# A change to a kernel

A Trainium2 kernel in Tile for eight cores. Each change is traced through the code before it is run; then its result is given, and at the end why.

## The inputs

From the reference program:

~~~python
kernel_name = 'mk_xattn_ffn_d1_seqx_r4_236a9b'
~~~

The reference program's inputs, by name, type and shape, before any split over the cores:

~~~text
x: bfloat16 [2, 1024, 256]
ctx_1024: bfloat16 [2, 154, 256]
L0_xattn_Wq: bfloat16 [256, 256]
L0_xattn_Wkv: bfloat16 [256, 512]
L0_xattn_Wout: bfloat16 [256, 256]
L0_xattn_bout: bfloat16 [256]
L0_ffn_Wg: bfloat16 [256, 8]
L0_ffn_W1: bfloat16 [8, 256, 512]
L0_ffn_W2: bfloat16 [8, 512, 256]
~~~

## The kernel

This version passes the check below.

~~~python
import numpy as np
import concourse.bass as bass
from concourse import mybir
BF = mybir.dt.bfloat16
F32 = mybir.dt.float32
F16 = mybir.dt.float16
ALU = mybir.AluOpType
ACTF = mybir.ActivationFunctionType
AX = mybir.AxisListType
RG = [list(range(8))]
def input_shard_spec():
    return {
        "ctx_1024": ("core_a", None, None),
        "L0_xattn_Wq": (None, ("core_b", "hbm")),
    }
def _consts():
    p = np.arange(128)
    f = np.zeros((128, 260), np.float32)
    f[:, 0:128] = np.eye(128)
    tab = [0.0, 2.0**-22, 2.0**-18, 2.0**-15, 2.0**-12, 2.0**-10, 2.0**-8, 2.0**-7, 1 / 64.0, 1 / 32.0]
    tab += [3 * k / 64.0 for k in range(1, 22)]
    tab += [127 / 128.0]
    tab = np.array(sorted(tab))
    assert len(tab) == 32
    wid = np.append(tab[1:], 1.0) - tab
    f[:, 128:160] = tab
    f[:, 160:192] = np.diff(tab, prepend=0.0)
    f[:, 192:224] = np.diff(wid, prepend=0.0)
    f[:, 224:256] = np.arange(32) / 32.0
    f[p, 256 + p // 32] = 1.0
    b = np.zeros((128, 565), np.float32)
    tri = BIG * (p[:, None] <= p[None, :])
    b[:, 0:128] = np.eye(128)
    b[:, 128:256] = tri
    b[:, 256:282] = BIG
    b[:, 282:308] = tri[:, 0:26]
    b[:, 308:436] = 1.0
    b[:, 436:564] = -1e30 * (p[:, None] < p[None, :])
    b[16::32, 564] = KROW
    return f, b
NC, NX = 154, 1024
HQ = 512
BIG = 1e38
KROW = 64.0
SAFE = 64.0
def kernel(tc, ins, outs):
    nc = tc.nc
    import ml_dtypes
    cf, cb = _consts()
    x, ctx = ins["x"], ins["ctx_1024"]
    Wq, Wkv, Wout, bout = ins["L0_xattn_Wq"], ins["L0_xattn_Wkv"], ins["L0_xattn_Wout"], ins["L0_xattn_bout"]
    Wg, W1, W2 = ins["L0_ffn_Wg"], ins["L0_ffn_W1"], ins["L0_ffn_W2"]
    out = outs[0]
    cf_d = nc.inline_tensor(cf, name="cf_d")
    cb_d = nc.inline_tensor(cb.astype(ml_dtypes.bfloat16), name="cb_d")
    ci_d = nc.inline_tensor(np.eye(128).astype(np.float16), name="ci_d")
    PE, ACT, DVE = mybir.EngineType.PE, mybir.EngineType.Activation, mybir.EngineType.DVE
    with tc.sbuf_pool(name="w", bufs=1) as wp, tc.sbuf_pool(name="wk", bufs=2) as wk, \
            tc.psum_pool(name="ps", bufs=1) as pp:
        pid_s = nc.sync.partition_id()
        nc.scalar.preload_act_table_set("natural_log_exp_and_others")
        cbt = wp.tile([128, 565], BF, name="cbt")
        identh = wp.tile([128, 128], F16, name="identh")
        cx = wp.tile([77, 2, 256], BF, name="cx")
        wq0 = wp.tile([128, 2, 64], BF, name="wq0")
        wkv0 = wp.tile([128, 2, 2, 64], BF, name="wkv0")
        xb = wp.tile([128, 8, 256], BF, name="xb")
        nc.scalar.dma_start(out=cx[:], in_=ctx[0].rearrange("(j p) d -> p j d", p=77))
        nc.scalar.dma_start(out=cbt[:], in_=cb_d[:, :])
        nc.scalar.dma_start(out=identh[:], in_=ci_d[:, :])
        nc.scalar.dma_start(out=wq0[:], in_=Wq.rearrange("(c p) n -> p c n", p=128))
        won = wp.tile([128, 2, 256], BF, name="won")
        nc.scalar.dma_start(out=won[:], in_=Wout.rearrange("(c p) n -> p c n", p=128))
        wgb = wp.tile([128, 2, 8], BF, name="wgb")
        nc.scalar.dma_start(out=wgb[:], in_=Wg.rearrange("(c p) n -> p c n", p=128))
        goff = (pid_s % 4) * 64
        for t0, t1 in ((0, 2), (2, 4), (4, 8)):
            nc.sync.dma_start(
                out=xb[:, t0:t1, :],
                in_=x[bass.ds(pid_s // 4, 1), 128 * t0:128 * t1, :].rearrange("o (t p) d -> p (o t) d", p=128))
            if t1 == 4:
                for s_ in range(2):
                    nc.sync.dma_start(out=wkv0[:, :, s_, :],
                                      in_=Wkv[:, bass.ds(goff + 256 * s_, 64)].rearrange("(c p) n -> p c n", p=128))
        ident = cbt[:, 0:128]
        tri = cbt[:, 128:256]
        ones32 = cbt[:, 308:340]
        mask2 = cbt[:, 128:308]
        woT = wp.tile([128, 2, 4, 4, 32], BF, name="woT")
        krow = wp.tile([128, 1], F32, name="krow")
        nc.gpsimd.tensor_copy(krow[:], cbt[:, 564:565])
        wqp = wp.tile([128, 2, 4, 32], F16, name="wqp")
        wkp = wp.tile([128, 2, 4, 32], F16, name="wkp")
        wv = wp.tile([128, 2, 64], F16, name="wv")
        va = wp.tile([128, 10, 4, 32], F16, name="va")
        qz = wp.tile([128, 4, NX], F16, name="qz")
        nc.gpsimd.memset(wqp[:].rearrange("p c h d -> p (c h d)").bitcast(F32), 0.0)
        nc.gpsimd.memset(wkp[:].rearrange("p c h d -> p (c h d)").bitcast(F32), 0.0)
        nc.gpsimd.memset(qz[:].rearrange("p h n -> p (h n)").bitcast(F32)[:, 0:1024], 0.0)
        nc.gpsimd.tensor_copy(wqp[:, :, :, 0:16], wq0[:].rearrange("p c (h d) -> p c h d", h=4))
        nc.gpsimd.tensor_copy(wkp[:, :, :, 0:16], wkv0[:, :, 0, :].rearrange("p c (h d) -> p c h d", h=4))
        nc.gpsimd.tensor_copy(wv[:], wkv0[:, :, 1, :])
        nc.gpsimd.memset(woT[:].rearrange("p c g h d -> p (c g h d)").bitcast(F32), 0.0)
        nc.gpsimd.memset(va[:].rearrange("p c h d -> p (c h d)").bitcast(F32), 0.0)
        nc.gpsimd.memset(qz[:].rearrange("p h n -> p (h n)").bitcast(F32)[:, 1024:2048], 0.0)
        cft = wp.tile([128, 260], F32, name="cft")
        nc.sync.dma_start(out=cft[:], in_=cf_d[:, :])
        identf = cft[:, 0:128]
        wop0 = wp.tile([128, 4, 256], BF, name="wop0")
        wop = wp.tile([128, 4, 264], F16, name="wop")
        nc.gpsimd.memset(wop0[:].rearrange("p g n -> p (g n)").bitcast(F32), 0.0)
        wo_v = Wout.rearrange("(g h d) n -> h d g n", g=4, h=4)
        for h in range(4):
            nc.sync.dma_start(out=wop0[32 * h:32 * h + 16, :, :], in_=wo_v[h])
        bo = wp.tile([128, 256], BF, name="bo")
        nc.sync.dma_start(out=bo[:], in_=bout.rearrange("(o n) -> o n", o=1).broadcast_to([128, 256]))
        xr = wp.tile([128, 2, 256], BF, name="xr")
        for H in range(2):
            for b in range(2):
                nc.sync.dma_start(out=xr[64 * b:64 * b + 64, H, :],
                                  in_=x[b, bass.ds(pid_s * 64 + 512 * H, 64), :])
        w1t = wp.tile([128, 8, 2, 512], BF, name="w1t")
        w2t = wp.tile([128, 8, 4, 256], BF, name="w2t")
        for e in range(0, 8, 2):
            nc.sync.dma_start(out=w1t[:, e:e + 2], in_=W1[e:e + 2].rearrange("e (c p) n -> p e c n", p=128))
        for e in range(0, 8, 2):
            nc.sync.dma_start(out=w2t[:, e:e + 2], in_=W2[e:e + 2].rearrange("e (c p) n -> p e c n", p=128))
        catT = wp.tile([128, 2, NC + NX], F16, name="catT")
        kT = wp.tile([128, 1280], F16, name="kT")
        st = wp.tile([128, 8, 6], F32, name="st")
        mv = wp.tile([128, 8, 2], F32, name="mv")
        rs = wp.tile([128, 8], F32, name="rs")
        xn = wp.tile([128, 8, 256], F16, name="xn")
        epst = wp.tile([128, 1], F32, name="epst")
        xrb = wp.tile([128, 2, 256], F32, name="xrb")
        x1 = wp.tile([128, 2, 256], F32, name="x1")
        xtT = wp.tile([128, 2, 2, 128], BF, name="xtT")
        pr = wp.tile([128, 8, 2], F32, name="pr")
        ones16 = wp.tile([128, 128], F16, name="ones16")
        wgs = wp.tile([128, 2, 2, 8], F16, name="wgs")
        xrl = wp.tile([128, 2, 8], F32, name="xrl")
        nc.gpsimd.tensor_copy(wop[:, :, 0:256], wop0[:])
        nc.gpsimd.tensor_copy(ones16[:], cbt[:, 308:436])
        for H in range(2):
            nc.gpsimd.tensor_tensor(out=xrb[:, H, :], in0=xr[:, H, :], in1=bo[:], op=ALU.add)
        def coll(o, i, **kw):
            with tc.collective(replica_groups=RG, shared_outs=[o], sems=1) as cc:
                (r,) = cc.sems
                inc = cc.remote_dma_broadcast_einops(o, i, remote_sem=r, **kw)
                cc.wait_inc(r, inc, acquire=[o])
        def mtile(name, shape=(128, 512), dt=F32):
            return pp.tile(list(shape), dt, name=name, tag="m", bufs=2)
        def stats(t):
            nc.vector.bn_stats(out=st[:, t, :], in_=xb[:, t, :])
            nc.vector.bn_aggr(out=mv[:, t, :], in_=st[:, t, :])
        def rstd(sl):
            nc.scalar.activation(out=rs[:, sl], in_=mv[:, sl, 1], func=ACTF.Ln, bias=epst[:])
            nc.scalar.activation(out=rs[:, sl], in_=rs[:, sl], func=ACTF.Exp, scale=-0.5)
        def norm(t):
            nc.vector.tensor_scalar(out=xn[:, t, :], in0=xb[:, t, :], scalar1=mv[:, t, 0:1], scalar2=rs[:, t:t + 1],
                                    op0=ALU.subtract, op1=ALU.mult)
        def trans(t, copy):
            pt = mtile("ptx", (128, 2, 2, 128), F16)
            for u in range(2):
                for kc in range(2):
                    nc.tensor.transpose(out=pt[:, kc, u, :], in_=xn[:, t + u, 128 * kc:128 * kc + 128], identity=identh[:])
            copy(out=catT[:, :, NC + 128 * t:NC + 128 * t + 256].rearrange("p c (u k) -> p c u k", u=2), in_=pt[:])
        def proj(w, c0, n, name):
            ps = mtile(name)
            for kc in range(2):
                nc.tensor.matmul(ps[:, 0:n], lhsT=w[:, kc].rearrange("p h d -> p (h d)"),
                                 rhs=catT[:, kc, c0:c0 + n], start=kc == 0, stop=kc == 1)
            return ps
        def vproj(c0, c1):
            ps = mtile("vps")
            for c in range(c0, c1):
                n = min(128, NC + NX - 128 * c)
                for kc in range(2):
                    nc.tensor.matmul(ps[0:n, 64 * (c - c0):64 * (c - c0) + 64], lhsT=catT[:, kc, 128 * c:128 * c + n],
                                     rhs=wv[:, kc, :], start=kc == 0, stop=kc == 1)
            n = min(128, NC + NX - 128 * (c1 - 1))
            nc.vector.tensor_copy(va[0:n, c0:c1, :, 0:16],
                                  ps[0:n, 0:64 * (c1 - c0)].rearrange("p (t h d) -> p t h d", t=c1 - c0, h=4))
        def vcopy(out, in_):
            nc.vector.tensor_copy(out, in_)
        groups = []
        ORDER = [[0, 3, 1, 4, 2], [0, 1, 6, 2, 7, 3, 8, 5, 4]]
        FULL = [[0, 1], [0, 1, 2, 3, 5]]
        for H in range(2):
            q0 = HQ * H
            last = 4 * H + 4
            for ci, c in enumerate(ORDER[H]):
                off = max(0, 128 * (c - 1) - 26 - q0)
                for hp in range(2):
                    groups.append(dict(H=H, c=c, off=off, hp=hp, extra=c == last, n=HQ - off, stop=ci == len(ORDER[H]) - 1))
        Sps, Pt, acc = {}, {}, {}
        def emit_S(k, s=None):
            g = groups[k]
            if s is None:
                s = pp.tile([128, 2, 512], F32, name="s", tag="s", bufs=2)
            Sps[k] = s
            q0 = HQ * g["H"]
            full = g["c"] in FULL[g["H"]]
            parts = [(g["c"], 0, g["n"])]
            if g["extra"]:
                parts.append((g["c"] + 1, 154, 26))
            for c, p0, n in parts:
                for i in range(2):
                    h = g["hp"] + 2 * i
                    r = slice(0, 128) if full else slice(64 * i, 64 * i + 64)
                    nc.tensor.matmul(s[:, i, p0:p0 + n], lhsT=kT[r, 128 * c:128 * c + 128],
                                     rhs=qz[r, h, q0 + HQ - n:q0 + HQ], start=True, stop=True,
                                     tile_position=None if full else (64 * i, 0))
        def emit_exp(k):
            g = groups[k]
            if g["hp"] == 0 and k not in Pt:
                Pt[k] = wk.tile([128, 4, 512], BF, name="P", tag="P", bufs=5)
            P = Pt[k - g["hp"]]
            n = 180 if g["extra"] else g["n"]
            nc.scalar.activation(out=P[:, g["hp"]:4:2, 0:n], in_=Sps[k][:, :, 0:n], func=ACTF.Exp)
            if g["hp"] == 1:
                d = 128 * (g["c"] - 1) - 26 - HQ * g["H"]
                if g["extra"]:
                    nc.vector.tensor_tensor(out=P[:, :, 0:180], in0=P[:, :, 0:180],
                                            in1=mask2.unsqueeze(1).broadcast_to([128, 4, 180]), op=ALU.min)
                elif d >= 0:
                    nc.vector.tensor_tensor(out=P[:, :, 0:128], in0=P[:, :, 0:128],
                                            in1=tri.unsqueeze(1).broadcast_to([128, 4, 128]), op=ALU.min)
                elif d == -26:
                    nc.vector.tensor_tensor(out=P[:, :, 0:102], in0=P[:, :, 0:102],
                                            in1=tri[:, 26:128].unsqueeze(1).broadcast_to([128, 4, 102]), op=ALU.min)
        pvs, sms = {}, {}
        def emit_pv(k):
            g = groups[k]
            H, c, off = g["H"], g["c"], g["off"]
            P = Pt[k - 1]
            if c == 0 and H not in pvs:
                pvs[H] = pp.tile([128, 512], F32, name="pv", tag="pv", bufs=1)
                sms[H] = pp.tile([128, 512], F32, name="sm", tag="sm", bufs=1)
            parts = [(c, off, 0, HQ - off)]
            if g["extra"]:
                parts.append((c + 1, HQ - 26, 154, 26))
            for cc_, o, p0, n in parts:
                for h in range(4):
                    nc.tensor.matmul(pvs[H][32 * h:32 * h + 32, o:o + n], lhsT=va[:, cc_, h, :],
                                     rhs=P[:, h, p0:p0 + n], start=c == 0, stop=g["stop"], tile_position=(0, 32 * h))
        def emit_sum(k):
            g = groups[k]
            H, c, off = g["H"], g["c"], g["off"]
            P = Pt[k - 1]
            parts = [(off, 0, HQ - off)]
            if g["extra"]:
                parts.append((HQ - 26, 154, 26))
            for o, p0, n in parts:
                for h in range(4):
                    nc.tensor.matmul(sms[H][32 * h:32 * h + 32, o:o + n], lhsT=ones32, rhs=P[:, h, p0:p0 + n],
                                     start=c == 0, stop=g["stop"], tile_position=(0, 32 * h))
        oTs, recs, rvs = {}, {}, {}
        def norm_out(H, a, b):
            if H not in oTs:
                oTs[H] = wk.tile([128, 512], F16, name="oT", tag="oT", bufs=2)
                recs[H] = wk.tile([128, 512], F32, name="rec", tag="rec", bufs=2)
            rec, oT = recs[H], oTs[H]
            nc.scalar.activation(out=rec[:, a:b], in_=sms[H][:, a:b], func=ACTF.Ln)
            nc.scalar.activation(out=rec[:, a:b], in_=rec[:, a:b], func=ACTF.Exp, scale=-1.0)
            nc.vector.tensor_tensor(out=oT[:, a:b], in0=pvs[H][:, a:b], in1=rec[:, a:b], op=ALU.mult)
        def exchange(H):
            rv = wp.tile([128, 8, 64], F16, name=f"rv{H}")
            rvs[H] = rv
            coll(rv[:], oTs[H][:].rearrange("p (s f) -> p s f", s=8), rearrange="R p S f -> S p R f")
        D = {}
        def router_weights1():
            cs = mtile("cs")
            for kc in range(2):
                nc.tensor.matmul(cs[:, 0:8], lhsT=onesb, rhs=wgb[:, kc, :], start=kc == 0, stop=kc == 1)
            wgc = wp.tile([128, 2, 8], F32, name="wgc")
            for kc in range(2):
                nc.vector.scalar_tensor_tensor(out=wgc[:, kc, :], in0=cs[:, 0:8], scalar=-1.0 / 256, in1=wgb[:, kc, :],
                                               op0=ALU.mult, op1=ALU.add)
            nc.vector.tensor_copy(wgs[:, :, 0, :], wgc[:])
            nc.vector.tensor_tensor(out=wgs[:, :, 1, :], in0=wgc[:], in1=wgs[:, :, 0, :], op=ALU.subtract)
            tp = mtile("wot", (128, 2, 256), BF)
            for kc in range(2):
                for c in range(2):
                    nc.tensor.transpose(out=tp[:, kc, 128 * c:128 * c + 128], in_=won[:, c, 128 * kc:128 * kc + 128], identity=ident)
            nc.vector.tensor_copy(woT[:, :, :, :, 0:16], tp[:].rearrange("p c (g h d) -> p c g h d", g=4, h=4))
        def router_weights2():
            ww = mtile("ww")
            for g in range(4):
                for kc in range(2):
                    nc.tensor.matmul(ww[:, 16 * g:16 * g + 16], lhsT=woT[:, kc, g].rearrange("p h d -> p (h d)"),
                                     rhs=wgs[:, kc].rearrange("p s e -> p (s e)"), start=kc == 0, stop=kc == 1)
            wws = wp.tile([128, 4, 2, 8], F32, name="wws")
            nc.vector.tensor_copy(wws[:], ww[:, 0:64].rearrange("p (g s e) -> p g s e", g=4, s=2))
            nc.gpsimd.tensor_tensor(out=wop[:, :, 256:264], in0=wws[:, :, 0, :], in1=wws[:, :, 1, :], op=ALU.add)
        def router_residual1():
            xrT = wp.tile([128, 3, 2, 128], BF, name="xrT")
            tp = mtile("xrt", (128, 3, 2, 128), BF)
            for j, src in enumerate((xr[:, 0, :], xr[:, 1, :], bo[:])):
                for kc in range(2):
                    nc.tensor.transpose(out=tp[:, j, kc, :], in_=src[:, 128 * kc:128 * kc + 128], identity=ident)
            nc.vector.tensor_copy(xrT[:], tp[:])
            D["xrT"] = xrT
        def router_residual2():
            xrT = D["xrT"]
            lp = mtile("xrl")
            for H in range(2):
                for i, j in enumerate((H, 2)):
                    for kc in range(2):
                        nc.tensor.matmul(lp[:, 16 * H:16 * H + 16], lhsT=xrT[:, j, kc, :], rhs=wgs[:, kc].rearrange("p s e -> p (s e)"),
                                         start=i + kc == 0, stop=i + kc == 2)
            xl = wp.tile([128, 2, 2, 8], F32, name="xl")
            nc.vector.tensor_copy(xl[:], lp[:, 0:32].rearrange("p (h s e) -> p h s e", h=2, s=2))
            nc.vector.tensor_tensor(out=xrl[:], in0=xl[:, :, 0, :], in1=xl[:, :, 1, :], op=ALU.add)
        def post1(H):
            y = mtile("y")
            for g in range(4):
                for b in range(2):
                    nc.tensor.matmul(y[64 * b:64 * b + 64, 0:264], lhsT=rvs[H][:, 4 * b + g, :], rhs=wop[:, g, :],
                                     start=g == 0, stop=g == 3, tile_position=(0, 64 * b))
            nc.vector.tensor_tensor(out=x1[:, H, :], in0=y[:, 0:256], in1=xrb[:, H, :], op=ALU.add)
            st2 = wk.tile([128, 6], F32, name="st2", tag="st2")
            mv2 = wk.tile([128, 2], F32, name="mv2", tag="mv2")
            nc.vector.bn_stats(out=st2[:], in_=x1[:, H, :])
            lg = wk.tile([128, 8], F32, name="lg", tag="lg")
            nc.vector.tensor_tensor(out=lg[:], in0=y[:, 256:264], in1=xrl[:, H, :], op=ALU.add)
            nc.vector.bn_aggr(out=mv2[:], in_=st2[:])
            mx = wk.tile([128, 1], F32, name="mx", tag="mx")
            nc.vector.tensor_reduce(out=mx[:], in_=lg[:], op=ALU.max, axis=AX.X, negate=True)
            D["mv2", H], D["lg", H], D["mx", H] = mv2, lg, mx
        def post2(H):
            mv2, lg, mx = D["mv2", H], D["lg", H], D["mx", H]
            rs2 = wk.tile([128, 1], F32, name="rs2", tag="rs2")
            nc.scalar.activation(out=rs2[:], in_=mv2[:, 1:2], func=ACTF.Ln, bias=epst[:])
            nc.scalar.activation(out=rs2[:], in_=rs2[:], func=ACTF.Exp, scale=-0.5)
            nb = wk.tile([128, 1], F32, name="nb", tag="nb")
            nc.vector.tensor_tensor(out=nb[:], in0=mx[:], in1=rs2[:], op=ALU.mult)
            D["rs2", H], D["nb", H] = rs2, nb
        def post2b(H):
            lg, rs2, nb = D["lg", H], D["rs2", H], D["nb", H]
            ex = wk.tile([128, 8], F32, name="ex", tag="ex")
            se = wk.tile([128, 1], F32, name="se", tag="se")
            nc.scalar.activation(out=ex[:], in_=lg[:], func=ACTF.Exp, scale=rs2[:], bias=nb[:], accum_out=se[:])
            D["ex", H], D["se", H] = ex, se
        def post3(H):
            ex, se = D["ex", H], D["se", H]
            if H == 0:
                post3b(H)
            nc.vector.reciprocal(out=se[:], in_=se[:])
            nc.vector.tensor_scalar(out=pr[:, :, H], in0=ex[:], scalar1=se[:], scalar2=None, op0=ALU.mult)
            if H == 1:
                post3b(H)
        def post3b(H):
            xt = wk.tile([128, 256], BF, name="xt", tag="xt")
            nc.vector.tensor_scalar(out=xt[:], in0=x1[:, H, :], scalar1=D["mv2", H][:, 0:1], scalar2=D["rs2", H][:],
                                    op0=ALU.subtract, op1=ALU.mult)
            D["xt", H] = xt
        def post4(H):
            tps = mtile("tps", (128, 2, 128), BF)
            for kc in range(2):
                nc.tensor.transpose(out=tps[:, kc, :], in_=D["xt", H][:, 128 * kc:128 * kc + 128], identity=ident)
            nc.vector.tensor_copy(xtT[:, :, H, :], tps[:])
        wnat = wp.tile([128, 8, 4, 32], F16, name="wnat")
        nc.gpsimd.memset(wnat[:].rearrange("p t h d -> p (t h d)").bitcast(F32), 0.0)
        am = wp.tile([128, 3], F32, name="am")
        nmax = wp.tile([128, 8, 4], F32, name="nmax")
        s4 = wp.tile([128, 4], F32, name="s4")
        safe = wp.tile([128, 1], mybir.dt.int32, name="safe")
        def bound1():
            nc.vector.tensor_reduce(out=am[:, 0:1], in_=qs[:], op=ALU.max, axis=AX.X, apply_absolute_value=True)
            nc.vector.tensor_reduce(out=am[:, 1:2], in_=kT[:, 0:NC + NX], op=ALU.max, axis=AX.X, apply_absolute_value=True)
            nc.vector.tensor_tensor(out=am[:, 2:3], in0=am[:, 0:1], in1=am[:, 1:2], op=ALU.mult)
        def bound2():
            bp = mtile("bp")
            nc.tensor.matmul(bp[0:1, 0:4], lhsT=am[:, 2:3], rhs=cft[:, 256:260], start=True, stop=True)
            nc.vector.tensor_scalar(out=s4[0:1, :], in0=bp[0:1, 0:4], scalar1=SAFE, scalar2=None, op0=ALU.is_le)
            nc.vector.tensor_reduce(out=safe[0:1, :], in_=s4[0:1, :], op=ALU.min, axis=AX.X)
        def guard():
            ok = nc.values_load(safe[0:1, 0:1], engines=[PE, ACT, DVE], min_val=0, max_val=1)
            with tc.If(ok == 0):
                sa, sb = Sps[10], Sps[11]
                saf, sbf = sa[:].rearrange("p a n -> p (a n)"), sb[:].rearrange("p a n -> p (a n)")
                for t in range(8):
                    for h in range(4):
                        w = 128 * t + 282
                        for c0 in range(0, w, 512):
                            c1 = min(c0 + 512, w)
                            o = saf[:, c0:c1] if c0 < 1024 else sbf[:, 0:c1 - c0]
                            d0, d1 = max(c0, w - 128), c1
                            nc.tensor.matmul(o, lhsT=qz[:, h, 128 * t:128 * t + 128], rhs=kT[:, c0:c1], start=True, stop=d0 >= d1)
                            if d0 < d1:
                                nc.tensor.matmul(o[:, d0 - c0:d1 - c0], lhsT=ident, rhs=cbt[:, 436 + d0 - w + 128:436 + d1 - w + 128],
                                                 start=False, stop=True)
                        nc.vector.tensor_reduce(out=nmax[:, t, h:h + 1], in_=saf[:, 0:min(w, 1024)], op=ALU.max, axis=AX.X)
                        if w > 1024:
                            nc.vector.tensor_reduce(out=am[:, 0:1], in_=sbf[:, 0:w - 1024], op=ALU.max, axis=AX.X)
                            nc.vector.tensor_tensor(out=nmax[:, t, h:h + 1], in0=nmax[:, t, h:h + 1], in1=am[:, 0:1], op=ALU.max)
                nc.vector.tensor_scalar(out=wnat[:, :, :, 16], in0=nmax[:], scalar1=-1.0 / KROW, scalar2=None, op0=ALU.mult)
                for t in range(8):
                    nc.tensor.matmul(saf[:, 128 * t:128 * t + 128], lhsT=wnat[:, t].rearrange("p h d -> p (h d)"), rhs=identh[:],
                                     start=True, stop=True)
                for H in range(2):
                    nc.vector.tensor_tensor(out=qs[:, HQ * H:HQ * H + HQ], in0=qs[:, HQ * H:HQ * H + HQ],
                                            in1=sa[:, H, :], op=ALU.add)
                    q_spread(H)
                for h in range(4):
                    r = slice(32 * h, 32 * h + 32)
                    for acc in (pvs[0], sms[0]):
                        nc.tensor.matmul(acc[r, :], lhsT=ones32, rhs=Pt[0][:, h, :], start=False, stop=True, tile_position=(0, 32 * h))
                for k in range(10):
                    emit_S(k, (sa, sb)[k % 2])
                    emit_exp(k)
                    if k in (1, 3, 5, 7):
                        emit_pv(k)
                        if k < 7:
                            emit_sum(k)
                emit_S(10, sa)
                emit_S(11, sb)
        onesb = cbt[:, 308:436]
        qs = wp.tile([128, NX], F16, name="qs")
        def q_spread(H):
            for h in range(4):
                r = slice(32 * h, 32 * h + 32)
                nc.vector.tensor_copy(qz[r, h, HQ * H:HQ * H + HQ], qs[r, HQ * H:HQ * H + HQ])
        man = tc.manual_schedule(engines={ACT, PE})
        man.__enter__()
        if True:
            nc.vector.memset(epst[:], 1e-5)
            nc.vector.memset(kT[:, NC + NX:1280], 0.0)
            cps = mtile("cps", (128, 2, 2, 128), BF)
            for j in range(2):
                for kc in range(2):
                    nc.tensor.transpose(out=cps[:, kc, j, 0:77], in_=cx[:, j, 128 * kc:128 * kc + 128], identity=ident[0:77, 0:77])
            nc.scalar.copy(out=catT[:, :, 0:NC].rearrange("p c (j k) -> p c j k", j=2), in_=cps[:, :, :, 0:77])
            stats(0)
            stats(1)
            rstd(slice(0, 2))
            stats(2)
            stats(3)
            rstd(slice(2, 4))
            ps = proj(wkp, 0, NC, "kps")
            nc.scalar.activation(out=kT[:, 0:NC], in_=ps[:, 0:NC], func=ACTF.Identity, bias=krow[:])
            norm(0)
            norm(1)
            trans(0, nc.scalar.copy)
            norm(2)
            norm(3)
            trans(2, nc.scalar.copy)
            for t in range(4, 8):
                stats(t)
            rstd(slice(4, 8))
            ps = mtile("qps")
            for j in range(2):
                for kc in range(2):
                    nc.tensor.matmul(ps[:, 256 * j:256 * j + 256], lhsT=wqp[:, kc].rearrange("p h d -> p (h d)"),
                                     rhs=catT[:, kc, NC + 256 * j:NC + 256 * j + 256], start=kc == 0, stop=kc == 1)
            nc.scalar.mul(out=qs[:, 0:HQ], in_=ps[:], mul=0.25)
            ps = proj(wkp, NC, HQ, "kps")
            nc.scalar.activation(out=kT[:, NC:NC + HQ], in_=ps[:], func=ACTF.Identity, bias=krow[:])
            norm(4)
            norm(5)
            q_spread(0)
            emit_S(0)
            emit_S(1)
            vproj(0, 5)
            norm(6)
            norm(7)
            def q_late():
                ps = proj(wqp, NC + HQ, HQ, "qps")
                nc.vector.tensor_scalar(out=qs[:, HQ:2 * HQ], in0=ps[:], scalar1=0.25, scalar2=None, op0=ALU.mult)
                q_spread(1)
            def k_late():
                ps = proj(wkp, NC + HQ, HQ, "kps")
                nc.vector.tensor_scalar(out=kT[:, NC + HQ:NC + 2 * HQ], in0=ps[:], scalar1=krow[:], scalar2=None, op0=ALU.add)
            hooks = {
                0: [lambda: trans(4, vcopy)],
                1: [lambda: trans(6, vcopy)],
                2: [k_late],
                3: [lambda: vproj(5, 9), lambda: vproj(9, 10)],
                5: [q_late],
                6: [bound1],
                8: [bound2],
                9: [guard],
                10: [router_weights1],
                11: [lambda: norm_out(0, 0, HQ), lambda: exchange(0)],
                12: [router_residual1],
                14: [router_weights2],
                15: [router_residual2],
                17: [lambda: post1(0)],
                20: [lambda: post2(0)],
                22: [lambda: post2b(0), lambda: post3(0)],
                24: [lambda: post4(0)],
            }
            NG = len(groups)
            pend, pends = [], []
            for k in range(NG):
                emit_exp(k)
                if k + 2 < NG:
                    emit_S(k + 2)
                lag = 3 if 10 <= k < 14 else 1
                new = pend and groups[pend[0]]["H"] < groups[k]["H"]
                if pends and pends[0] not in pend and (pends[0] <= k - lag - 1 or new):
                    emit_sum(pends.pop(0))
                while pend and (pend[0] <= k - lag or new):
                    emit_pv(pend.pop(0))
                    if new:
                        while pends:
                            emit_sum(pends.pop(0))
                        new = False
                if groups[k]["hp"] == 1:
                    pend.append(k)
                    pends.append(k)
                for f in hooks.get(k, []):
                    f()
            while pends:
                if pend and pend[0] <= pends[0]:
                    emit_pv(pend.pop(0))
                emit_sum(pends.pop(0))
            norm_out(1, 0, HQ)
        exchange(1)
        Y = wp.tile([128, 8, 2, 256], BF, name="Y")
        units = [(ep, H) for H in range(2) for ep in range(4)]
        F = {}
        def ffn1(ui):
            ep, H = units[ui]
            hps = pp.tile([128, 2, 4, 128], F32, name="hps", tag="s", bufs=2)
            for j in range(2):
                for fc in range(4):
                    for kc in range(2):
                        nc.tensor.matmul(hps[:, j, fc, :], lhsT=w1t[:, 2 * ep + j, kc, 128 * fc:128 * fc + 128],
                                         rhs=xtT[:, kc, H, :], start=kc == 0, stop=kc == 1)
            F[ui] = hps
        def ffn1_keep(ui):
            pre = wk.tile([128, 2, 4, 128], F16, name="pre", tag="pre", bufs=2)
            nc.scalar.copy(out=pre[:], in_=F[ui][:])
            F[ui] = pre
        def ffn_gelu(ui):
            hT = wk.tile([128, 2, 4, 128], BF, name="hT", tag="hT", bufs=8)
            nc.scalar.activation(out=hT[:], in_=F[ui][:], func=ACTF.Gelu)
            F[ui] = hT
        def ffn2(ui):
            ep, H = units[ui]
            yps = pp.tile([128, 2, 256], F32, name="yps", tag="m", bufs=2)
            for j in range(2):
                for fc in range(4):
                    nc.tensor.matmul(yps[:, j, :], lhsT=F[ui][:, j, fc, :], rhs=w2t[:, 2 * ep + j, fc, :],
                                     start=fc == 0, stop=fc == 3)
            F[ui] = yps
        def ffn_keep(ui):
            ep, H = units[ui]
            nc.scalar.copy(out=Y[:, 2 * ep:2 * ep + 2, H, :], in_=F[ui][:])
        ffn1(0)
        ffn1_keep(0)
        ffn1(1)
        ffn1_keep(1)
        ffn1(2)
        post1(1)
        ffn1(3)
        post2(1)
        post2b(1)
        post3(1)
        post4(1)
        ffn_gelu(2)
        ffn_gelu(3)
        rp = wp.tile([128, 8, 2], F32, name="rp")
        coll(rp[:], pr[:], rearrange="R p S f -> S p R f")
        rpf = rp[:].rearrange("p r f -> p (r f)")
        thr = cft[:, 128:160]
        NR = 4
        lo = wid = None
        steps = [[], [4, -2], [5, -3], [6, -10]]
        acts = [[("g", 0), ("g", 1)], [("k", 2), ("g", 4)], [("k", 3), ("g", 5)], [("k", 0), ("g", 6)]]
        for r in range(NR):
            for u in steps[r]:
                if u > 0:
                    ffn1(u)
                else:
                    ffn2(-u % 10)
            cmp_ = wk.tile([128, 32, 16], F16, name="cmp", tag="cmp")
            nc.vector.tensor_tensor(out=cmp_[:], in0=rpf.unsqueeze(1).broadcast_to([128, 32, 16]),
                                    in1=thr.unsqueeze(2).broadcast_to([128, 32, 16]), op=ALU.is_ge)
            c8 = wk.tile([128, 32, 8], F16, name="c8", tag="c8")
            nc.vector.tensor_tensor(out=c8[:], in0=cmp_[:, :, 0:8], in1=cmp_[:, :, 8:16], op=ALU.add)
            tot = pp.tile([128, 512], F32, name="tot", tag="sm", bufs=1)
            for i in range(8):
                nc.tensor.matmul(tot[:, 0:32], lhsT=ones16[:], rhs=c8[:, :, i], start=i == 0, stop=i == 7)
            for a, u in acts[r]:
                if a == "g":
                    ffn_gelu(u)
                else:
                    ffn_keep(u)
            lw = wk.tile([128, 2], F32, name="lw", tag="lw")
            if r == 0:
                ind = wk.tile([128, 2, 32], F32, name="ind", tag="ind")
                nc.vector.scalar_tensor_tensor(out=ind[:, 0, :], in0=tot[:, 0:32], scalar=256.0, in1=cft[:, 160:192],
                                               op0=ALU.is_ge, op1=ALU.mult)
                nc.vector.scalar_tensor_tensor(out=ind[:, 1, :], in0=tot[:, 0:32], scalar=256.0, in1=cft[:, 192:224],
                                               op0=ALU.is_ge, op1=ALU.mult)
                nc.vector.tensor_reduce(out=lw[:], in_=ind[:], op=ALU.add, axis=AX.X)
                lo, wid = lw[:, 0:1], lw[:, 1:2]
            else:
                ind = wk.tile([128, 32], F32, name="indr", tag="indr")
                nc.vector.scalar_tensor_tensor(out=ind[:], in0=tot[:, 0:32], scalar=256.0, in1=thr, op0=ALU.is_ge, op1=ALU.mult)
                nc.vector.tensor_reduce(out=lw[:, 0:1], in_=ind[:], op=ALU.max, axis=AX.X)
                w2_ = wk.tile([128, 1], F32, name="w2_", tag="w2_")
                nc.vector.tensor_scalar(out=w2_[:], in0=wid, scalar1=1.0 / 32, scalar2=None, op0=ALU.mult)
                lo, wid = lw[:, 0:1], w2_[:]
            if r < NR - 1:
                th = wk.tile([128, 32], F32, name="th", tag="th")
                nc.vector.tensor_scalar(out=th[:], in0=cft[:, 224:256], scalar1=wid, scalar2=lo, op0=ALU.mult, op1=ALU.add)
                thr = th[:]
        tha = wp.tile([128, 8], F32, name="tha")
        lof = wp.tile([128, 1], F32, name="lof")
        nc.vector.tensor_copy(lof[:], lo)
        coll(tha[:].rearrange("p (r f) -> p r f", f=1), lof[:], repeat="R p f -> S p R f")
        ffn1(7)
        ffn2(1)
        ffn_keep(1)
        ffn_gelu(7)
        ffn2(4)
        ffn_keep(4)
        ffn2(5)
        ffn_keep(5)
        sel = wp.tile([128, 8, 2], F32, name="sel")
        nc.vector.tensor_tensor(out=sel[:], in0=pr[:], in1=tha[:].unsqueeze(2).broadcast_to([128, 8, 2]), op=ALU.is_ge)
        key = wp.tile([128, 8, 2], F32, name="key")
        nc.vector.scalar_tensor_tensor(out=key[:], in0=sel[:], scalar=2.0**-40, in1=pr[:], op0=ALU.max, op1=ALU.mult)
        km = wp.tile([128, 2], F32, name="km")
        nc.vector.tensor_reduce(out=km[:], in_=key[:].rearrange("p e t -> p t e"), op=ALU.max, axis=AX.X)
        gt = wp.tile([128, 2, 8], F32, name="gt")
        dgs = wp.tile([128, 2, 8, 128], BF, name="dgs")
        for tt in range(2):
            nc.vector.scalar_tensor_tensor(out=gt[:, tt, :], in0=key[:, :, tt], scalar=km[:, tt:tt + 1], in1=pr[:, :, tt],
                                           op0=ALU.is_equal, op1=ALU.mult)
            of = wp.tile([128, 256], BF, name=f"of{tt}")
            rvo = wp.tile([128, 8, 256], BF, name=f"rvo{tt}")
            acc_ = pp.tile([128, 512], F32, name="acc_", tag="pv", bufs=1)
            for e in range(8):
                nc.vector.tensor_scalar(out=dgs[:, tt, e, :], in0=ident, scalar1=gt[:, tt, e:e + 1], scalar2=None, op0=ALU.mult)
            for e in range(8):
                nc.tensor.matmul(acc_[:, 0:256], lhsT=dgs[:, tt, e, :], rhs=Y[:, e, tt, :], start=e == 0, stop=e == 7)
            nc.vector.tensor_tensor(out=of[:], in0=acc_[:, 0:256], in1=x1[:, tt, :], op=ALU.add)
            coll(rvo[:], of[:], repeat="R p f -> S p R f")
            for b in range(2):
                nc.sync.dma_start(out=out[b, 512 * tt:512 * tt + 512, :].rearrange("(r i) d -> i r d", r=8),
                                  in_=rvo[64 * b:64 * b + 64, :, :])
            if tt == 0:
                ffn2(6)
                ffn_keep(6)
                ffn2(7)
                ffn_keep(7)
        man.__exit__(None, None, None)
~~~

## The check

Each version is built for the chip and then run in the instruction-level simulator with its race detector on. The run must end, and the outputs must be finite and agree with the reference within bounds. A version can fail by a data race, a semaphore race, a deadlock, NaN or inf, wrong values, a read of memory that it has not written, or a refusal by the build. The simulator fills memory that was never written with NaN and refuses most reads of bytes that still belong to an earlier tile. Tile gives a tile its slot at its first write; tiles of one tag take their slots in the order in which the code first writes them, while other ready work may be reordered; a deadlock over slots is found when the kernel is built.

## Change 1, to the kernel above

~~~diff
--- before.py
+++ after.py
@@ -363,12 +363,19 @@
         wnat = wp.tile([128, 8, 4, 32], F16, name="wnat")
         nc.gpsimd.memset(wnat[:].rearrange("p t h d -> p (t h d)").bitcast(F32), 0.0)
         am = wp.tile([128, 3], F32, name="am")
+        am4 = wp.tile([128, 4], F32, name="am4")
         nmax = wp.tile([128, 8, 4], F32, name="nmax")
         s4 = wp.tile([128, 4], F32, name="s4")
         safe = wp.tile([128, 1], mybir.dt.int32, name="safe")
+        def absmax(o, i):
+            nc.vector.tensor_reduce(out=o, in_=i, op=ALU.max, axis=AX.X, apply_absolute_value=True)
         def bound1():
-            nc.vector.tensor_reduce(out=am[:, 0:1], in_=qs[:], op=ALU.max, axis=AX.X, apply_absolute_value=True)
-            nc.vector.tensor_reduce(out=am[:, 1:2], in_=kT[:, 0:NC + NX], op=ALU.max, axis=AX.X, apply_absolute_value=True)
+            absmax(am4[:, 0:1], qs[:, 0:HQ])
+            absmax(am4[:, 2:3], kT[:, 0:NC + HQ])
+        def bound1b():
+            absmax(am4[:, 3:4], kT[:, NC + HQ:NC + NX])
+            absmax(am4[:, 1:2], qs[:, HQ:NX])
+            nc.vector.tensor_tensor(out=am[:, 0:2], in0=am4[:, 0:3:2], in1=am4[:, 1:4:2], op=ALU.max)
             nc.vector.tensor_tensor(out=am[:, 2:3], in0=am[:, 0:1], in1=am[:, 1:2], op=ALU.mult)
         def bound2():
             bp = mtile("bp")
@@ -376,9 +383,10 @@
             nc.vector.tensor_scalar(out=s4[0:1, :], in0=bp[0:1, 0:4], scalar1=SAFE, scalar2=None, op0=ALU.is_le)
             nc.vector.tensor_reduce(out=safe[0:1, :], in_=s4[0:1, :], op=ALU.min, axis=AX.X)
         def guard():
-            ok = nc.values_load(safe[0:1, 0:1], engines=[PE, ACT, DVE], min_val=0, max_val=1)
+            ok = nc.values_load(safe[0:1, 0:1], engines=[PE, ACT, DVE],
+                                skip_runtime_bounds_check_because="the value is only compared with 0")
             with tc.If(ok == 0):
-                sa, sb = Sps[10], Sps[11]
+                sa, sb = Sps[12], Sps[13]
                 saf, sbf = sa[:].rearrange("p a n -> p (a n)"), sb[:].rearrange("p a n -> p (a n)")
                 for t in range(8):
                     for h in range(4):
@@ -406,16 +414,17 @@
                 for h in range(4):
                     r = slice(32 * h, 32 * h + 32)
                     for acc in (pvs[0], sms[0]):
-                        nc.tensor.matmul(acc[r, :], lhsT=ones32, rhs=Pt[0][:, h, :], start=False, stop=True, tile_position=(0, 32 * h))
-                for k in range(10):
+                        nc.tensor.matmul(acc[r, :], lhsT=ones32, rhs=Pt[8][:, h, :], start=False, stop=True, tile_position=(0, 32 * h))
+                for k in range(12):
+                    if k < 10:
+                        Pt[k] = Pt[8]
                     emit_S(k, (sa, sb)[k % 2])
                     emit_exp(k)
-                    if k in (1, 3, 5, 7):
+                    if k < 10 and k % 2:
                         emit_pv(k)
-                        if k < 7:
-                            emit_sum(k)
-                emit_S(10, sa)
-                emit_S(11, sb)
+                        emit_sum(k)
+                emit_S(12, sa)
+                emit_S(13, sb)
         onesb = cbt[:, 308:436]
         qs = wp.tile([128, NX], F16, name="qs")
         def q_spread(H):
@@ -475,14 +484,12 @@
             hooks = {
                 0: [lambda: trans(4, vcopy)],
                 1: [lambda: trans(6, vcopy)],
-                2: [k_late],
+                2: [k_late, bound1],
                 3: [lambda: vproj(5, 9), lambda: vproj(9, 10)],
-                5: [q_late],
-                6: [bound1],
+                5: [q_late, bound1b],
                 8: [bound2],
-                9: [guard],
                 10: [router_weights1],
-                11: [lambda: norm_out(0, 0, HQ), lambda: exchange(0)],
+                11: [guard, lambda: norm_out(0, 0, HQ), lambda: exchange(0)],
                 12: [router_residual1],
                 14: [router_weights2],
                 15: [router_residual2],
~~~

### Trace

**Step 1. The hunks.**
- Hunk 1 adds the SBUF tile `am4` [128, 4] F32 and the helper `absmax`. It splits `bound1` into `bound1` (first halves of `qs` and `kT`) and `bound1b` (second halves, a pairwise max into `am[:, 0:2]`, then the product into `am[:, 2:3]`).
- Hunk 2 changes the `values_load` keywords in `guard` and takes `Sps[12], Sps[13]` (PSUM tag "s") as scratch.
- Hunk 3, in the guarded branch: the closing matmul reads `Pt[8]`, groups 0 to 11 are redone, groups below 10 share `Pt[8]` (tag "P"), `emit_pv` and `emit_sum` run for five odd k, and S(12), S(13) are rebuilt.
- Hunk 4 moves the hooks: `bound1` to k=2, `bound1b` to k=5, `guard` to k=11 ahead of `norm_out(0, ...)`.

**Step 2. Are the halves written before they are read?** `bound1` reads `qs[:, 0:512]` and `kT[:, 0:666]`. The lines before the loop write `qs[:, 0:HQ]`, `kT[:, 0:NC]` and `kT[:, NC:NC + HQ]`, covering both. At k=5 the list is `[q_late, bound1b]`, and `q_late` writes `qs[:, HQ:2 * HQ]`. `k_late` at k=2 wrote `kT[:, 666:1178]`, which is exactly `kT[:, NC + HQ:NC + NX]`. All the bytes have writers earlier in the code, and Tile tracks those dependencies, same-engine ones included.

**Step 3. Do the strided operands pair correctly?** Column 0 holds q low, 1 q high, 2 k low, 3 k high. `am4[:, 0:3:2]` selects columns 0 and 2; `am4[:, 1:4:2]` selects 1 and 3. The max is (q, k) in `am[:, 0:2]`, and the product goes to `am[:, 2:3]`, which `bound2` reads at k=8. Every column of `am4` is written. Both inputs start at partition 0 in SBUF, so the VectorE quadrant hazard of the Trainium skill's VectorE page does not arise. A new tile of 16 bytes of data is small growth. The value equals the old bound.

**Step 4. What has been issued when the guard comes?** Groups 0 to 9 are H=0 (five chunks by two) and 10 to 27 are H=1. Running the loop:
- k=1 appends 1; k=2 issues pv(1); k=3 issues sum(1) and appends 3.
- The pattern repeats: k=8 issues pv(7), k=9 issues sum(7) and appends 9.
- k=10: `lag` is 3, `new` is true because group 9 has H=0, so pv(9) is issued and then sum(9).
- k=11: exp(11), S(13), `pend` is empty, 11 is appended, then `guard`.

Before the guard, therefore, pv and sum of 1, 3, 5, 7 and 9 are all issued. The branch redoes `k < 10 and k % 2`, the same five. The counts agree.

The old branch redid sums only for `k < 7`, although sum(7) had been issued at k=9 ahead of the hooks. A taken old branch would thus have lost sum(7) from the denominator. As that version passes, its branch is very probably not taken on these inputs. The new bound is the same number, so the same choice follows.

**Step 5. Are `Sps[12]` and `Sps[13]` the live slots?** Tag "s" has two slots. S(12) is first written at k=10 after exp(10) is issued, S(13) at k=11 after exp(11). Both exist and neither has been read by its exp. The old scratch 10 and 11 would by then belong to earlier tiles; the new indices are right. The branch overwrites them, and `emit_S(12, sa)` and `emit_S(13, sb)` restore them with the later `qz`. Exp(12) and exp(13) follow the guard in code.

**Step 6. Which P tiles may still be touched?** "P" has five slots: Pt[0], 2, 4, 6, 8, and then Pt[10] takes Pt[0]'s slot at k=10. Touching Pt[0] at k=11 would keep its slot held past k=10, where Pt[10] is first written. `Pt[k] = Pt[8]` precedes each `emit_exp(k)` for k below 10, and the closing matmul names `Pt[8]`. Pt[8]'s slot is not wanted until Pt[18] at k=18. Trips by hand:
- k=0 writes heads 0 and 2 of Pt[8]; k=1 heads 1 and 3; pv(1) and sum(1) read `Pt[k - 1]`, now Pt[8].
- k=6, 7 (c=4, off=358, extra): exp writes columns 0:180, the mask covers 180, pv reads 0:154 and 154:180. No stale column is read.
- k=8, 9: c=2, stop is true.
- k=10, 11: `Pt[10]` exists, c=0, d is negative and not -26, so no mask; pv(11) is issued only at k=14, after the rewrite.

Could the single buffer let exp(2) overwrite what pv(1) still reads? Tile orders that write-after-read.

**Step 7. Are the accumulators still free?** `guard` stands before `norm_out(0, 0, HQ)` in the list at 11, so `pvs[0]` and `sms[0]` are corrected before the Ln and the multiply read them. `pvs[1]` has one shared slot and is first written by pv(11) at k=14. The closing `start=False` matmul now meets an already stopped group. Then `start=c == 0` at k=1 clears the bits on each head's quadrant and overwrites 0:512, off being 0, so on a chip what it added would disappear.

**Step 8. Can the later guard make a cycle?** ACT and PE follow code order. The If needs DVE, PE and ACT together. PE before it needs exp(9) to exp(11) and the "m" slots for `cs` and `wot` at k=10, which DVE frees by reading them; the slot before those, `bp`, was read at k=8. DVE readers of `cs` and `wot` may fall on either side of the If, because the branch takes no "m" tile. The next "m" user, `xrt` at k=12, comes after. Pt[10]'s slot waits only for pv(1) and sum(1). No cycle appears.

**Step 9. The `values_load` keywords.** `min_val` and `max_val` go, and `skip_runtime_bounds_check_because` arrives with a string. The builder's signature is not printed, and the Trainium skill does not say. The value only feeds `ok == 0`; no address is formed from it. `safe` is written at k=8, ahead of the load.

**Step 10. Weighing.** No fault was found. The riskiest new access is the branch's use of P tiles after Pt[10] has taken Pt[0]'s slot, closed by `Pt[k] = Pt[8]`; next comes the scratch, closed by `sa, sb = Sps[12], Sps[13]`. The set of redone groups matches what was issued by k=11. What remains open is the unseen keyword and how the builder treats the moved If. The forecast is that the version passes.

Verdict before the run: it passes the check (chance of passing: 87 in 100).

### Result

The version passed the check.

## Why change 1 passed

A near version read memory that it had not written, or went out of bounds:

~~~text
concourse.bass_interp.WorkerFailure: Worker process crashed during simulation: 1 (exit code 1), 2 (exit code 1), 3 (exit code 1), 4 (exit code 1), 5 (exit code 1), 6 (exit code 1), 7 (exit code 1), 8 (exit code 1)
Worker 1 raised RuntimeError: Attempt to read data for sbuf tensor P_395 (id: 53) accessed memory that's partially uninitialized
(The other workers' errors are in this exception's `raised`, and on stderr.)
~~~

From that version to this one:

~~~diff
--- before.py
+++ after.py
@@ -43,5 +43,5 @@
 BIG = 1e38
 KROW = 64.0
-SAFE = 0.0
+SAFE = 64.0
 def kernel(tc, ins, outs):
     nc = tc.nc
~~~

The version passes because `tc.If(ok == 0)` is not entered on these inputs. The branch as changed holds a fault.

The closing matmul now reads `rhs=Pt[8][:, h, :]`, all 512 columns. Group 8 has c=2, so off = 128·1 − 26 = 102 and n = 410, and the Exp writes only columns 0:410. Pt[8] is the fifth tile of a five-slot tag, so columns 410:512 were never written. In the kernel before the change the same line read `Pt[0]`, where c=0 gives off=0 and all 512 columns are written.

The near version differs only in `SAFE = 0.0`. The test `op0=ALU.is_le` against 0 then gives 0, the branch runs, and a P tile is reported as "partially uninitialized". The message names `P_395`, not the reader; the closing matmul is likely it, since every other read of P in the branch stays inside written columns. With `SAFE = 64.0` the instructions are the same, so a clean run means the branch was skipped.

The rule is the check's: no read of unwritten memory. On a chip (not run) the added values are probably harmless, because `start=c == 0` at k=1 then overwrites columns 0:512.

The trace in hindsight. Step 4 decided it: the branch "is very probably not taken". The result settles that, and the unseen keyword of step 9, where the trace relied on an unprinted signature.

Step 10 is false: "No fault was found", and the use of P "closed by `Pt[k] = Pt[8]`". The closing matmul stands before that line and reads 512 columns, of which 410 are written. Step 6 noted that this matmul "names `Pt[8]`" without checking the width, and step 7 followed only where the sum goes. The recounts of issued groups (1, 3, 5, 7, 9), of pv(11) at k=14 and of Pt[18] hold. The trace's approval of the branch itself is unsupported: this run does not execute it.

To carry over. When a full-width read is moved to another tile of the same tag, compare its width with the columns that tile's own writer filled, and do so inside a conditional branch too, because a pass that skips the branch says nothing about it.
